# A change to a kernel

A Trainium2 kernel in raw Bass. Each change is traced through the code before it is run; then its result is given, and at the end why.

## The inputs

The reference program's inputs, by name, type and shape:

~~~text
L0_attn_x: float32 [4, 512, 256]
L0_attn_Wx: float32 [512, 256]
L0_attn_Wz: float32 [512, 256]
L0_attn_WB: float32 [8192, 256]
L0_attn_WC: float32 [8192, 256]
L0_attn_Wdt: float32 [64, 256]
L0_attn_Wlam: float32 [64, 256]
L0_attn_Wth: float32 [4096, 256]
L0_attn_A_log: float32 [64]
L0_attn_Bn_w: float32 [128]
L0_attn_Cn_w: float32 [128]
L0_attn_B_bias: float32 [64, 128]
L0_attn_C_bias: float32 [64, 128]
L0_attn_Wout: float32 [256, 512]
L0_ffn_Wr: float32 [64, 256]
L0_ffn_Wg: float32 [64, 256, 96]
L0_ffn_Wu: float32 [64, 256, 96]
L0_ffn_Wd: float32 [64, 96, 256]
~~~

## The kernel

This version passes the check below. Parts that the changes do not touch are left out, as marked.

~~~python
from contextlib import ExitStack
import numpy as np
import concourse.bass as bass
from concourse import mybir
F32 = mybir.dt.float32
F32R = mybir.dt.float32r
ALU = mybir.AluOpType
ACT = mybir.ActivationFunctionType
AX_X = mybir.AxisListType.X
P = 128
BATCH, SEQ, D = 4, 512, 256
SG = 2
KD = D // P
NE, NI, TOPK = 64, 96, 8
GE = 4
GT = GE * NI // P
NG = NE // GE
GW = 3 * GT * D
PIECE = GW // GT
NT = NG * GT
TT = SEQ // P
RT = SG * TT
NU = NT * SG
LAG = SG
NH, HP, NS = 64, 8, 128
NP = NH // 2
CL = 64
NC = SEQ // CL
DIN = NH * HP
KI = DIN // P
UN = 4
PW = 2 * HP
ROWW = 2 * SEQ + NC
BCW, THW = 4 * KD * P, KD * P
EPS_LN, EPS_NORM = 1e-5, 1e-6
MAGIC = 12582912.0
TWO_PI = 6.283185
class Signal:
    def __init__(self, every, ctx, nc, name, ahead=0, unit=1):
        self.sem, self.first, self.unit = ctx.enter_context(nc.semaphore(name)), 1 + ahead, unit
        every.append(self)
    def at(self, n):
        return n * self.unit + self.first
def split_matmul(e, dst, pairs, start, stop):
    n, c, ins = len(pairs) * 3, 0, None
    for (ah, al), (mh, ml) in pairs:
        for a, m in ((ah, mh), (al, mh), (ah, ml)):
            ins = e.matmul(dst, a, m, start=start and c == 0, stop=stop and c == n - 1,
                           skip_group_check=not (start and stop))
            c += 1
    return ins
def build(nc, x_in, w_ffn, w_router, w_bc, w_th, w_x, w_z, w_dtl, w_dth, a_log, w_out, bias_in, norm_w_in,
          sel_ffn_in, ident_in, cst_in, out):
    with ExitStack() as ctx:
        signals = []
        def ev(name, ahead=0):
            return Signal(signals, ctx, nc, name, ahead)
        def arr(name):
            return Signal(signals, ctx, nc, name, unit=16)
        def sb_in(c):
            return lambda name, shape, dt=F32: c.enter_context(nc.sbuf_tensor(name, shape, dt))
        bank = [ctx.enter_context(nc.psum_tensor(f"bank{i}", [P, SEQ], F32)) for i in range(8)]
# ... lines 63 to 73 left out
        CST = {}
# ... lines 75 to 102 left out
        comb_dram = nc.dram_tensor("comb_dram", [NE, 2, SG, SEQ], F32R, kind="Internal").ap().bitcast(F32)
# ... lines 104 to 106 left out
        rot = [sb(f"rot{i}", [P, 4, SEQ]) for i in range(2)]
# ... lines 108 to 118 left out
        st = sb("st", [P, 32 * NC])
        ysb = sb("ysb", [P, TT, DIN])
        decay_t = sb("decay_t", [P, NC, NP, 2])
        rows = sb("rows", [P, ROWW], F32R)
        rrow = sb("rrow", [P, 4, SEQ], F32R)
# ... lines 124 to 136 left out
        one, cum = sb("one", [P, 1]), sb("cum", [P, SEQ])
        ones = one[:, :].to_broadcast([P, SEQ])
        ytmp = cum[0:CL, :]
        afr, rnd = ths, turns
        dth = rot[0][0:NH, 0, :]
        alpha = rot[0][0:NH, 1, :]
        alpha0 = rot[0][0:NH, 2, :]
        dect = rot[0][0:NH, 3, :]
        hrow = rot[1][0:NH, 0:3, :].rearrange("p a b -> p (a b)")[:, 0:ROWW]
        dtk = tmp[:, 0, :].rearrange("p (s t n) -> p s t n", s=2, t=TT)
        lamk = tmp[:, 1, :].rearrange("p (s t n) -> p s t n", s=2, t=TT)
# ... lines 148 to 153 left out
        silu_z = [sqt[:, 0, :], sqt[:, 1, :], sqs[:, 0, :], sqs[:, 1, :]]
        gated = rot[1]
        row_dram = nc.dram_tensor("row_dram", [NP, 4, ROWW], F32R, kind="Internal").ap().bitcast(F32)
        rr_dram = [nc.dram_tensor(f"rr_dram{i}", [2, 8, SEQ], F32R, kind="Internal").ap().bitcast(F32) for i in range(2)]
# ... lines 158 to 170 left out
        PHASES = 2 + SG
        e_xo = ev("e_xo")
        def end_phase(e, n):
            e.drain().then_inc(e_phase.sem, 1)
            e.wait_ge(e_phase.sem, e_phase.at(5 * (n + 1)))
            e.nop(nofuse=True)
        def stream(s):
            if isinstance(s, int):
                return lambda k: xs[:, s, k, :]
            return lambda k: xs[:, bass.ds(s, 1), k, :].rearrange("p a t -> p (a t)")
        e_rb = ev("e_rb")
        LN_TILES = [(xc, sq, xn, xh, xl, std, rstd, bank[2], bank[3]),
# ... lines 183 to 221 left out
        def layernorm_act(e, r, streams, between, split=False):
# ... lines 223 to 229 left out
            between()
            if not split:
                return
            for r, x, xc, sq, xn, h, l, std, rstd, mb, vb in runs:
# ... lines 234 to 237 left out
        def router_pe(e, s, r):
            e.wait_ge(e_xn.sem, e_xn.at(KD * (r + 1)))
            x = (xn, xn1)[s]
            for t in range(TT):
                for k in range(KD):
                    ins = e.matmul(lgb[:, (s * TT + t) * NE:(s * TT + t + 1) * NE], x[:, k, t * P:(t + 1) * P], wr_sb[:, k, :],
                                   start=k == 0, stop=k == KD - 1)
            ins.then_inc(e_lg.sem, 1)
        def comb_pe(e, f):
            e.wait_ge(e_comb.sem, e_comb.at(f + 1))
            e.nop(nofuse=True)
            for s in range(SG):
                for t in range(TT):
                    ins = e.transpose(ctb[s][0:NE, t * P:(t + 1) * P], comb[:, s * TT + t, :], ident[:, :])
            ins.then_inc(e_ct.sem, 1)
        CHAIN = 6
        def router_dve(e, f):
            n = [0]
            def step(ins):
                ins.then_inc(e_chain.sem, 1)
                n[0] += 1
                e.wait_ge(e_chain.sem, e_chain.at(f * CHAIN + n[0]))
                e.nop(nofuse=True)
# ... lines 261 to 278 left out
        def comb_dve(e, f):
            e.wait_ge(e_ch.sem, e_ch.at(f + 1))
            for s in range(SG):
                ins = e.tensor_tensor(comb_l[:, s, :], ctb[s][0:NE, :], comb_h[:, s, :].bitcast(F32), ALU.subtract)
            ins.then_inc(e_cl.sem, 1)
        def router_act(e, f):
            e.wait_ge(e_sub.sem, e_sub.at(f + 1))
            e.activation(ex[:, :, :], lg[:, :, :], ACT.Exp).then_inc(e_ex.sem, 1)
        def comb_act(e, f):
            e.wait_ge(e_ct.sem, e_ct.at(f + 1))
            for s in range(SG):
                ins = e.activation(comb_h[:, s, :], ctb[s][0:NE, :], ACT.Copy)
            ins.then_inc(e_ch.sem, 1)
        def router_sp(e, f):
            e.wait_ge(e_ch.sem, e_ch.at(f + 1))
            e.nop(nofuse=True)
            e.dma_start(comb_dram[:, 0], comb_h[:, :, :].bitcast(F32)).then_inc(a_combw.sem, 16)
            e.wait_ge(e_cl.sem, e_cl.at(f + 1))
            e.nop(nofuse=True)
            e.dma_start(comb_dram[:, 1], comb_l[:, :, :].bitcast(F32)).then_inc(a_combw.sem, 16)
            e.wait_ge(a_combw.sem, a_combw.at(2 * (f + 1)))
            e.nop(nofuse=True)
        DOWNS = NU + LAG
        SPLITS = NG * GT
# ... lines 303 to 306 left out
        def each_group(e, f, body):
            for g in range(2):
                body(g, f * NG + g, 0, True, False)
            with e.Fori(1, NG // 2 - 1) as it:
                for g in range(2):
                    body(g, f * NG + it * 2 + g, it, False, False)
            for g in range(2):
                body(g, f * NG + NG - 2 + g, NG // 2 - 1, False, True)
# ... lines 315 to 317 left out
        def ffn_pe(e, f):
            def down(i, s):
                for m in range(KD):
                    ins = split_matmul(e, acc(s, m)[:, :],
                                       [((wd(w_hi[i // GT], i % GT, m), wd(w_lo[i // GT], i % GT, m)),
                                         (h_hi[hslot(i, s)][:, :], h_lo[hslot(i, s)][:, :]))], False, False)
                ins.then_inc(e_down.sem, 1)
            def group(g, G, it, first, last):
                def gate_up(i, s):
                    u = (G * GT + i) * SG + s
                    x = [(xhs[s][:, k, :], xls[s][:, k, :]) for k in range(KD)]
                    e.wait_ge(e_h.sem, e_h.at(u + 1 - 2))
                    split_matmul(e, gate_bank[s][:, :],
                                          [((wg(w_hi[g], k, i), wg(w_lo[g], k, i)), x[k]) for k in range(KD)], True, True).then_inc(e_g.sem, 1)
                    e.wait_ge(e_h1.sem, e_h1.at(u + 1 - 2))
                    split_matmul(e, up_bank[s][:, :],
                                          [((wu(w_hi[g], k, i), wu(w_lo[g], k, i)), x[k]) for k in range(KD)], True, True).then_inc(e_u.sem, 1)
                for i in range(GT):
                    if i == 0:
                        e.wait_ge(e_wP.sem, e_wP.at(GT * G + 2))
                    if i == 1:
                        e.wait_ge(e_wP.sem, e_wP.at(GT * G + 3))
                    start = first and g == 0 and i == 0
                    if start:
                        for s in range(SG):
# ... lines 343 to 350 left out
                    for s in range(SG):
                        u = (G * GT + i) * SG + s
                        if not start:
                            gate_up(i, s)
                        if i == 0 and s == 0:
                            e.wait_ge(a_comb[g].sem, a_comb[g].at(f * (NG // 2) + it + 1))
                        e.wait_ge(e_silu.sem, e_silu.at(u + 1))
                        e.matmul(gate_bank[s][:, :], sel[:, i, :], comb_rows[g][:, s, :], start=True, stop=True).then_inc(e_cb.sem, 1)
                        if not start:
                            e.wait_ge(e_hl.sem, e_hl.at(u + 1 - LAG))
                            down((g * GT + i - 1) % (2 * GT), s)
# ... lines 362 to 365 left out
        def ffn_start_act(e, f):
            e.wait_ge(a_wraw[0].sem, a_wraw[0].at(f * (NG // 2) + 1))
            for i in range(GT):
                e.activation(piece(w_hi[0], i), piece(w_raw[0], i), ACT.Copy).then_inc(e_wA.sem, 1)
        def ffn_act(e, f):
            def silu(u, s):
                e.wait_ge(e_g.sem, e_g.at(u + 1))
                e.wait_ge(e_h1.sem, e_h1.at(u + 1 - 2))
                e.activation(sg[s][:, :], gate_bank[s][:, :], ACT.Silu).then_inc(e_silu.sem, 1)
            def group(g, G, it, first, last):
                for i in range(GT):
                    for s in range(SG):
                        u = (G * GT + i) * SG + s
                        if first and g == 0 and i == 0:
                            if s == 0:
                                silu(u, 0)
# ... lines 382 to 387 left out
                        e.activation(h_hi[hslot(i, s)][:, :], hf[s][:, :], ACT.Copy).then_inc(e_hh.sem, 1)
                        if s or (last and g):
                            continue
                        nx = 1 - g
# ... lines 392 to 398 left out
        def ffn_pool(e, f):
            def lo(s, i):
                e.tensor_tensor(piece(w_lo[s], i), piece(w_raw[s], i), piece(w_hi[s], i).bitcast(F32), ALU.subtract).then_inc(e_wP.sem, 1)
            for i in range(GT):
                e.wait_ge(e_wA.sem, e_wA.at(f * SPLITS + i + 1))
                lo(0, i)
            def group(g, G, it, first, last):
                if not (last and g):
                    for i in range(GT):
                        e.wait_ge(e_wA.sem, e_wA.at(GT * (G + 1) + i + 1))
                        lo(1 - g, i)
            each_group(e, f, group)
        def ffn_start_dve(e, f):
            for m in range(KD):
                e.memset(wd(w_hi[1], GT - 1, m).bitcast(F32), 0.0)
                e.memset(wd(w_lo[1], GT - 1, m).bitcast(F32), 0.0)
            for sl in range(3 - LAG, 3):
                e.memset(h_hi[sl][:, :].bitcast(F32), 0.0)
                ins = e.memset(h_lo[sl][:, :].bitcast(F32), 0.0)
            ins.then_inc(e_hz.sem, 1)
        def ffn_dve(e, f):
            def group(g, G, it, first, last):
                for i in range(GT):
                    for s in range(SG):
# ... lines 423 to 425 left out
                        e.tensor_tensor(h1[s][:, :], sg[s][:, :], up_bank[s][:, :], ALU.mult).then_inc(e_h1.sem, 1)
                        if first and g == 0 and i == 0 and s == 0:
                            comb_dve(e, f)
                        e.wait_ge(e_cb.sem, e_cb.at(u + 1))
# ... lines 430 to 440 left out
        def ffn_load_sp(e, f):
            for g in range(2):
                e.dma_start(w_raw[g][:, :], w_ffn[g]).then_inc(a_wraw[g].sem, 16)
        def ffn_sp(e, f):
            def group(g, G, it, first, last):
                e.wait_ge(e_cb.sem, e_cb.at(SG * GT * (G - 1)))
                n = it * 2 + g
                src = comb_dram[n * GE:(n + 1) * GE] if isinstance(n, int) else comb_dram[bass.ds(n * GE, GE), :, :, :]
                e.dma_start(comb_rows[g][:, :, :].bitcast(F32), src.rearrange("n h s t -> (n h) s t")).then_inc(a_comb[g].sem, 16)
                if not last:
                    e.wait_ge(e_wP.sem, e_wP.at(GT * (G + 1)))
                    e.dma_start(w_raw[g][:, :], w_ffn[bass.ds(n + 2, 1), :, :].rearrange("a p c -> (a p) c")).then_inc(a_wraw[g].sem, 16)
            each_group(e, f, group)
        ffn_streams = [stream(s) for s in range(SG)]
        def ffn_begin_pe(e, f, r):
            layernorm_pe(e, r, ffn_streams)
            for s in range(SG):
                router_pe(e, s, r + s)
            e.wait_ge(e_xl.sem, e_xl.at(KD * SG * (f + 1)))
        def ffn_begin_act(e, f, r):
            layernorm_act(e, r, ffn_streams, lambda: ffn_start_act(e, f), True)
        def ffn_begin_dve(e, f, r):
            layernorm_dve(e, r, ffn_streams, lambda: ffn_start_dve(e, f), f)
# ... lines 464 to 467 left out
        e_th, e_dtb, e_ths, e_tu, e_cum = ev("e_th", 1), ev("e_dtb"), ev("e_ths"), ev("e_tu"), ev("e_cum")
        e_rnd, e_nfr, e_afr, e_cs = ev("e_rnd"), ev("e_nfr"), ev("e_afr"), ev("e_cs")
        e_rB, e_rC, e_aB, e_xb, e_xcc = ev("e_rB"), ev("e_rC", 2), ev("e_aB"), ev("e_xb"), ev("e_xcc")
        e_t, e_R, e_D, e_xw, e_xp = ev("e_t", 6), ev("e_R"), ev("e_D"), ev("e_xw"), ev("e_xp")
# ... lines 472 to 476 left out
        W = [bank[4], bank[5], bank[6], bank[7]]
        XBANK = [bank[0], bank[1]]
        SSB, YB = bank[2], bank[3]
        pair_w = lambda w, i, k: w[:, (i * KD + k) * P:(i * KD + k + 1) * P]
        xn_k = [xn[:, k, 0:SEQ] for k in range(KD)]
        y4 = lambda a: a.rearrange("p (k h d) -> p k h d", k=NC, h=2 * UN)
        xbanks = [bank[3], W[3], W[0], W[1]]
        def prep_pe(e, b, r):
            def inner(t):
                for k in range(KD):
                    ins = e.matmul(xbanks[t][:, :], xn[:, k, t * P:(t + 1) * P], wx_sb[:, k, :], start=k == 0, stop=k == KD - 1)
                ins.then_inc(e_p2.sem, 1)
# ... lines 489 to 507 left out
            e.nop(nofuse=True)
            for k in range(NC):
                ins = e.matmul(W[2][CL:P, k * CL:(k + 1) * CL], dect[:, k * CL:(k + 1) * CL], ident[0:NH, 0:NH],
                               start=True, stop=True)
            ins.then_inc(e_p5.sem, 1)
            A_pe(e, b * NP + 2, 2, b * (NP // 2) + 2)
        def prep_act(e, b):
# ... lines 515 to 541 left out
            e.wait_ge(e_p5.sem, e_p5.at(b + 1))
            src = W[2][CL:P, :].rearrange("p (k a q) -> p k q a", k=NC, a=2)
            e.activation(decay_t[CL:P, :, :, :], src, ACT.Copy).then_inc(e_p3.sem, 1)
        PREP_STEPS = 10
        e_pd, e_pu, e_p6 = ev("e_pd"), ev("e_pu"), ev("e_p6")
        sp_e, sp_u, sp_l = rot[1][:, 0:2, :], rot[1][:, 2:4, :], btr
        hm, tm = (lambda a: a[0:NH, 0, :]), (lambda a: a[:, 1, :])
        tok = lambda a, s: a[:, 1, (s - 1) * TT * NH:s * TT * NH].rearrange("p (t n) -> p t n", t=TT)
        steps_of = lambda s: W[1 + s][:, :].rearrange("p (t n) -> p t n", t=TT)[:, :, 0:NH]
        tail_of = lambda s: W[1 + s][:, :].rearrange("p (t n) -> p t n", t=TT)[:, :, NH:]
        def prep_dve(e, b):
            n = [0]
            def step(ins):
                ins.then_inc(e_pd.sem, 1)
                n[0] += 1
                e.wait_ge(e_pd.sem, e_pd.at(b * PREP_STEPS + n[0]))
            starts = lambda a: a.rearrange("p (k c) -> p k c", k=NC)[:, :, 0:1]
            e.memset(st_in[:, :], 0.0)
            e.memset(one[:, :], 1.0)
# ... lines 561 to 583 left out
            e.memset(hrow[:, 2 * SEQ:2 * SEQ + 1], 0.0)
            ends = dect.rearrange("p (k c) -> p k c", k=NC)[:, 0:NC - 1, CL - 1]
            e.tensor_copy(hrow[:, 2 * SEQ + 1:ROWW], ends).then_inc(e_p4.sem, 1)
            e.wait_ge(e_p3.sem, e_p3.at(3 * b + 2))
# ... lines 588 to 602 left out
        def attn_load_sp(e, b):
            for s in range(2):
                e.dma_start(th_raw[s][:, :], w_th[s]).then_inc(a_th[s].sem, 16)
                e.dma_start(wb_raw[s][:, :], w_bc[s]).then_inc(a_wb[s].sem, 16)
            for dst, src in ((wx_sb, w_x), (wdtl_sb, w_dtl), (wdth_sb, w_dth),
                             (bias, bias_in), (norm_w, norm_w_in), (neg_a, a_log)):
                e.dma_start(dst[:], src).then_inc(a_aw.sem, 16)
        def early_sp(e, b):
            for i in range(2):
                e.wait_ge(e_pj.sem, e_pj.at(4 * (b * NP + 1 + i)))
                e.nop(nofuse=True)
                e.dma_start(wb_raw[i][:, :], w_bc[2 + i]).then_inc(a_wb[i].sem, 16)
        def prep_sp(e, b):
            for hl, src, evt in ((0, hrow_hi, (e_p3, 3 * b + 2)), (1, hrow_lo, (e_p4b, b + 1))):
# ... lines 617 to 619 left out
                for a in range(2):
                    r = slice(a * NP, (a + 1) * NP)
                    e.dma_start(row_dram[:, 2 * a + hl, 0:SEQ], src[r, 0:SEQ]).then_inc(a_roww.sem, 16)
                    e.dma_start(row_dram[:, 2 * a + hl, 2 * SEQ:ROWW], src[r, 2 * SEQ:ROWW]).then_inc(a_roww.sem, 16)
# ... lines 624 to 631 left out
        def T_pe(e, m, j, cnt):
            e.wait_ge(a_th[j % 2].sem, a_th[j % 2].at(cnt))
            e.wait_ge(e_bt.sem, e_bt.at(2 * (m - 2)))
            for k in range(KD):
                ins = e.matmul(W[2][:, :], pair_w(th_raw[j % 2], 0, k), xn_k[k], start=k == 0, stop=k == KD - 1)
            ins.then_inc(e_th.sem, 1)
            e.wait_ge(e_H.sem, e_H.at(m - 2))
            r = slice(32 * (j % 4), 32 * (j % 4) + 4)
            e.matmul(W[3][:, :], row_sel[r, :], rows[r, 0:SEQ], start=True, stop=True).then_inc(e_dtb.sem, 1)
        def T_dve1(e, m, j):
            e.wait_ge(e_ths.sem, e_ths.at(m + 1))
            e.wait_ge(e_dtb.sem, e_dtb.at(m + 1))
            e.wait_ge(e_nfr.sem, e_nfr.at(m))
            e.tensor_tensor(turns[:, :], ths[:, :], W[3][:, :], ALU.mult).then_inc(e_tu.sem, 1)
            e.wait_ge(e_tu.sem, e_tu.at(m + 1))
            e.tensor_tensor_scan(cum[:, :], ones, turns[:, :], 0.0, ALU.mult, ALU.add).then_inc(e_cum.sem, 1)
        def T_dve2(e, m, j):
            e.wait_ge(e_rnd.sem, e_rnd.at(m + 1))
            e.wait_ge(e_cs.sem, e_cs.at(m))
            e.wait_ge(e_cum.sem, e_cum.at(m + 1))
            e.scalar_tensor_tensor(nfr[:, :], rnd[:, :], MAGIC, cum[:, :], ALU.subtract, ALU.subtract).then_inc(e_nfr.sem, 1)
        def T_act1(e, m, j):
            e.wait_ge(e_th.sem, e_th.at(m + 1))
            e.wait_ge(e_tu.sem, e_tu.at(m))
            e.wait_ge(e_cs.sem, e_cs.at(m))
            e.activation(ths[:, :], W[2][:, :], ACT.Copy, scale=float(1 / (2 * np.pi))).then_inc(e_ths.sem, 1)
        def T_act2(e, m, j):
            e.wait_ge(e_cum.sem, e_cum.at(m + 1))
            e.wait_ge(e_nfr.sem, e_nfr.at(m))
            e.activation(rnd[:, :], cum[:, :], ACT.Identity, bias=magic[:, 0:1]).then_inc(e_rnd.sem, 1)
        def T_act3(e, m, j):
            e.wait_ge(e_nfr.sem, e_nfr.at(m + 1))
            e.wait_ge(e_t.sem, e_t.at(2 * (m - 1)))
            e.activation(afr[:, :], nfr[:, :], ACT.Abs).then_inc(e_afr.sem, 1)
            e.activation(sn[j % 2][:, :], nfr[:, :], ACT.Sin, scale=-TWO_PI)
            e.wait_ge(e_afr.sem, e_afr.at(m + 1))
            e.activation(cs[j % 2][:, :], afr[:, :], ACT.Sin, scale=-TWO_PI, bias=half_pi[:, 0:1]).then_inc(e_cs.sem, 1)
        def A_pe(e, m, j, cnt, parts=range(4)):
            if parts[0] == 0:
                e.wait_ge(a_wb[j % 2].sem, a_wb[j % 2].at(cnt))
            for i in parts:
                e.wait_ge(e_X.sem, e_X.at(4 * m + i - 1))
                for k in range(KD):
                    ins = e.matmul(XBANK[i % 2][:, :], pair_w(wb_raw[j % 2], i, k), xn_k[k], start=k == 0, stop=k == KD - 1)
                ins.then_inc(e_pj.sem, 1)
        def ss_pe(e, m, j):
            if j % 2 == 0:
                e.wait_ge(e_sr.sem, e_sr.at(m // 2 if isinstance(m, int) else m >> 1))
            for ty in range(2):
                e.wait_ge(e_sqs.sem, e_sqs.at(2 * m + ty + 1))
                c = (j % 2) * 2 + ty
                e.matmul(SSB[:, :], one_hot[:, 6 - 2 * c:6 - 2 * c + P], sqs[:, ty, :],
                         start=c == 0, stop=c == 3, skip_group_check=True).then_inc(e_ssm.sem, 1)
        def A_act(e, m, j, parts=range(4)):
            if parts[0] == 0:
                e.wait_ge(e_t.sem, e_t.at(2 * (m - 3)))
            for i in parts:
                e.wait_ge(e_pj.sem, e_pj.at(4 * m + i + 1))
                e.activation(xbc[j % 4][:, i, :], XBANK[i % 2][:, :], ACT.Copy)
                if i % 2 == 0:
                    e.wait_ge(e_sqs.sem, e_sqs.at(2 * m + i // 2))
                e.activation(sqt[:, i % 2, :], XBANK[i % 2][:, :], ACT.Square).then_inc(e_X.sem, 1)
        def A_pool(e, m, types=range(2)):
            for ty in types:
                e.wait_ge(e_X.sem, e_X.at(4 * m + 2 * ty + 2))
                e.wait_ge(e_ssm.sem, e_ssm.at(2 * (m - 1) + ty + 1))
                e.tensor_tensor(sqs[:, ty, :], sqt[:, 0, :], sqt[:, 1, :], ALU.add).then_inc(e_sqs.sem, 1)
        def R_act(e, gm):
            e.wait_ge(e_ssm.sem, e_ssm.at(4 * (gm + 1)))
            e.wait_ge(a_r1.sem, a_r1.at(gm))
            e.activation(stdr, SSB[0:8, :], ACT.Sqrt, scale=1.0 / NS, bias=eps_nm[0:8, 0:1]).then_inc(e_sr.sem, 1)
        def R_dve(e, gm):
            e.wait_ge(a_r1.sem, a_r1.at(gm + 1))
            e.wait_ge(a_r2.sem, a_r2.at(2 * gm))
            e.reciprocal(rc[:, :], rc_in[:, :]).then_inc(e_rc.sem, 1)
            e.wait_ge(e_rc.sem, e_rc.at(2 * gm + 1))
            e.tensor_copy(rc_hi[:, :], rc[:, :]).then_inc(e_rc.sem, 1)
            e.wait_ge(e_rc.sem, e_rc.at(2 * gm + 2))
            e.tensor_tensor(rc_lo[:, :], rc[:, :], rc_hi[:, :].bitcast(F32), ALU.subtract).then_inc(e_rl.sem, 1)
        e_rc = ev("e_rc")
        def R_sp(e, gm, par, cnt):
            e.wait_ge(e_sr.sem, e_sr.at(gm + 1))
            e.nop(nofuse=True)
            e.wait_ge(e_rl.sem, e_rl.at(gm))
            e.nop(nofuse=True)
            e.dma_start(rc_in[:, :], stdr.rearrange("r (c w) -> r c w", w=32)).then_inc(a_r1.sem, 16)
            e.wait_ge(e_rl.sem, e_rl.at(gm + 1))
            e.nop(nofuse=True)
            for hl, src in ((0, rc_hi), (1, rc_lo)):
                dst = rr_dram[par][hl].rearrange("r (c w) -> (r c) w", w=32)
                e.dma_start(dst, src[:, :].bitcast(F32)).then_inc(a_r2.sem, 16)
            e.wait_ge(a_r2.sem, a_r2.at(2 * (gm + 1)))
            e.nop(nofuse=True)
            e.wait_ge(e_rC.sem, e_rC.at(2 * (gm - 1)))
            e.nop(nofuse=True)
            for a in range(2):
                src = rr_dram[par].rearrange("h (g a) t -> a h g t", a=2)[a]
                e.dma_start(rrow[32 * par + 2 * a:32 * par + 2 * a + 2, :, :].bitcast(F32), src).then_inc(a_rr[par].sem, 16)
        def F_pe(e, n, j, cnt):
            par = (j // 2) % 2
            if j % 2 == 0:
                e.wait_ge(a_rr[par].sem, a_rr[par].at(2 * cnt))
            e.wait_ge(e_M.sem, e_M.at(n - 1))
            r = slice(32 * par, 32 * par + 4)
            for ty, evt in ((0, e_rB), (1, e_rC)):
                e.matmul(W[ty][:, :], row_sel[r, :], rrow[r, (j % 2) * 2 + ty, :], start=True, stop=True).then_inc(evt.sem, 1)
        def F_pe2(e, n, j, with_T):
            e.wait_ge(e_ths.sem, e_ths.at(n + 2 if with_T else n + 1))
            r = slice(32 * j, 32 * j + 4)
            e.matmul(W[2][:, :], row_sel[r, :], rows[r, SEQ:2 * SEQ], start=True, stop=True).then_inc(e_aB.sem, 1)
        def F_dve1(e, n, j):
            e.wait_ge(e_X.sem, e_X.at(4 * (n + 1)))
            for ty, src, dst in ((0, e_rB, e_xb), (1, e_rC, e_xcc)):
                e.wait_ge(src.sem, src.at(n + 1))
                for i in (2 * ty, 2 * ty + 1):
                    ins = e.scalar_tensor_tensor(xbc[j][:, i, :], xbc[j][:, i, :], norm_w[:, i:i + 1], W[ty][:, :], ALU.mult, ALU.mult)
                ins.then_inc(dst.sem, 1)
        def F_dve2(e, n, j):
            p2, dk = j % 2, dks[j % 2]
            e.wait_ge(e_aB.sem, e_aB.at(n + 1))
            e.wait_ge(e_M.sem, e_M.at(n - 1))
            e.tensor_tensor_scan(dk, constant("shift_mask"), W[2][:, :], 0.0, ALU.add, ALU.mult).then_inc(e_D.sem, 1)
            e.wait_ge(e_D.sem, e_D.at(n + 1))
            e.wait_ge(e_xp.sem, e_xp.at(n + 1))
            e.wait_ge(e_S.sem, e_S.at(n - 1))
            dend = dk.rearrange("p (c w) -> p c w", w=CL)[:, :, CL - 1:CL].to_broadcast([P, 2 * TT, PW])
            e.scalar_tensor_tensor(xwp[p2][:, :].rearrange("p (c w) -> p c w", w=PW), dend, constant("last_row"),
                                             x1p[j][:, :].rearrange("p (c w) -> p c w", w=PW), ALU.add, ALU.mult).then_inc(e_xw.sem, 1)
        def F_dve3(e, n, j, q, types):
            if types[0] == 0:
                e.wait_ge(e_xcc.sem, e_xcc.at(n + 1))
                e.wait_ge(e_cs.sem, e_cs.at(n + 1))
                e.wait_ge(e_Y.sem, e_Y.at(n - 1))
                e.wait_ge(e_R.sem, e_R.at(n))
            X, R, c, s = xbc[j], rot[j % 2], cs[j % 2], sn[j % 2]
            for ty in types:
                bias_of = lambda i: bias[:, bass.ds(q, 1) if not isinstance(q, int) else slice(q, q + 1), i:i + 1].rearrange("p a c -> p (a c)")
                for o, i, f in ((R[:, 2 * ty, :], 2 * ty, c), (tmp[:, 2 * ty, :], 2 * ty + 1, s),
                                (R[:, 2 * ty + 1, :], 2 * ty, s), (tmp[:, 2 * ty + 1, :], 2 * ty + 1, c)):
                    ins = e.scalar_tensor_tensor(o, X[:, i, :], bias_of(i), f[:, :], ALU.add, ALU.mult)
                ins.then_inc(e_t.sem, 1)
        def F_pool(e, n, j, types):
            R = rot[j % 2]
            for ty in types:
                e.wait_ge(e_t.sem, e_t.at(2 * n + ty + 1))
                e.tensor_tensor(R[:, 2 * ty, :], R[:, 2 * ty, :], tmp[:, 2 * ty, :], ALU.subtract)
                ins = e.tensor_tensor(R[:, 2 * ty + 1, :], R[:, 2 * ty + 1, :], tmp[:, 2 * ty + 1, :], ALU.add)
            if ty == 1:
                ins.then_inc(e_R.sem, 1)
        def XP_pool(e, n, j, q):
            e.wait_ge(e_Y.sem, e_Y.at(n - 3))
            mask = constant("chunk_mask").rearrange("p (c k d) -> p c k d", c=2 * TT, k=2)
            for dst, src in ((x1p, x1), (x2p, x2)):
                v = src[:, bass.ds(2 * q, 2) if not isinstance(q, int) else slice(2 * q, 2 * q + 2), :, :]
                v = v.rearrange("p a t d -> p (a t) d").unsqueeze(2).to_broadcast([P, 2 * TT, 2, HP])
                ins = e.tensor_tensor(dst[j % 4][:, :].rearrange("p (c k d) -> p c k d", c=2 * TT, k=2), v, mask, ALU.mult)
            ins.then_inc(e_xp.sem, 1)
        def K1_pe(e, p, j, with_F, with_T):
            R = rot[j % 2]
            e.wait_ge(e_R.sem, e_R.at(p + 1))
            e.wait_ge(e_tu.sem, e_tu.at(p + 1 + with_F + with_T))
            e.nop(nofuse=True)
            for a in range(2):
                if a and with_F:
                    e.wait_ge(e_xb.sem, e_xb.at(p + 2))
                    e.nop(nofuse=True)
                dst, h = W[3 if a == 0 else 0], slice(CL * a, CL * a + CL)
                for k in range(NC):
                    o = dst[CL * (k % 2):CL * (k % 2) + CL, CL * (k // 2):CL * (k // 2) + CL]
                    for eo in range(2):
                        ins = e.matmul(o, R[h, eo, CL * k:CL * k + CL], R[h, 2 + eo, CL * k:CL * k + CL],
                                       start=eo == 0, stop=eo == 1)
            ins.then_inc(e_G.sem, 1)
            for eo in range(2):
                if with_F:
                    e.wait_ge((e_xcc, e_D)[eo].sem, (e_xcc, e_D)[eo].at(p + 2))
                for t in range(TT):
                    ins = e.transpose(W[1 + eo][:, t * P:(t + 1) * P], R[:, eo, t * P:(t + 1) * P], ident[:, :])
                ins.then_inc(e_bte.sem, 1)
        def K_act(e, p, j):
            for eo in range(2):
                e.wait_ge(e_bte.sem, e_bte.at(2 * p + eo + 1))
                e.wait_ge(e_S.sem, e_S.at(p))
                e.activation(btr[:, eo, :], W[1 + eo][:, :], ACT.Copy).then_inc(e_bt.sem, 1)
        def K_dve1(e, p, j):
            e.wait_ge(e_G.sem, e_G.at(p + 1))
            e.wait_ge(e_D.sem, e_D.at(p + 1))
            e.wait_ge(e_Y.sem, e_Y.at(p))
            half, dk = slice(0, SEQ // 2), dks[j % 2]
            for a in range(2):
                g, c = W[3 if a == 0 else 0][:, half], slice(a * SEQ // 2, (a + 1) * SEQ // 2)
                e.tensor_tensor(m1[:, c], g, dk[:, c], ALU.mult)
                ins = e.tensor_tensor(m2[:, c], g, constant("diag_mask")[:, c], ALU.mult)
            ins.then_inc(e_M.sem, 1)
        def K2_pe(e, p, j):
            e.wait_ge(e_bt.sem, e_bt.at(2 * (p + 1)))
            e.wait_ge(e_xw.sem, e_xw.at(p + 1))
            e.wait_ge(e_M.sem, e_M.at(p + 1))
            xw = xwp[j % 2][:, :].rearrange("p (a t w) -> p a t w", a=2, t=TT)
            S = W[3]
            for eo in range(2):
                for t in range(TT):
                    nk = 2 if t < TT - 1 else 1
                    o = S[:, eo * 128:(eo + 1) * 128].rearrange("p (a d k) -> p a k d", a=2, d=HP)[:, :, 2 * t + 1:2 * t + 1 + nk, :]
                    i = xw[:, :, t, :].rearrange("p a (k d) -> p a k d", k=2)[:, :, 0:nk, :]
                    e.matmul(o, btr[:, eo, t * P:(t + 1) * P], i, start=True, stop=True)
            r = slice(32 * j, 32 * j + 4)
            ends = rows[r, 2 * SEQ:ROWW].unsqueeze(1).to_broadcast([4, 32, NC])
            e.matmul(S[:, 256:512].rearrange("p (c k) -> p c k", k=NC), row_sel[r, :], ends, start=True, stop=True).then_inc(e_S.sem, 1)
        def K_dve2(e, p, j):
            e.wait_ge(e_S.sem, e_S.at(p + 1))
            e.wait_ge(e_Y.sem, e_Y.at(p))
            v = lambda a: a.rearrange("p (c k) -> p c k", k=NC)[:, :, 1:NC]
            e.tensor_tensor(v(st_in[:, :]), v(W[3][:, 0:256]),
                                      constant("head_mask").rearrange("p (c k) -> p c k", k=NC - 1), ALU.mult).then_inc(e_sm.sem, 1)
            e.wait_ge(e_sm.sem, e_sm.at(p + 1))
            e.tensor_tensor_scan(st[:, :], W[3][:, 256:512], st_in[:, :], 0.0, ALU.mult, ALU.add).then_inc(e_H.sem, 1)
        def Y_pe(e, p, j, yev):
            if j == 0:
                e.wait_ge(e_yev.sem, e_yev.at(yev))
            R, y, hist = rot[j % 2], YB[:, :].rearrange("p (k w) -> p k w", k=NC), st[:, :].rearrange("p (o w k) -> p o w k", o=2, k=NC)
            c16 = slice(PW * j, PW * j + PW)
            c4 = lambda a: a.rearrange("p (c k d) -> p c k d", k=2, d=HP)
            for a in range(2):
                for t in range(TT):
                    o = y[0:CL, 2 * t:2 * t + 2, PW * j + HP * a:PW * j + HP * a + HP]
                    for n, (m, x) in enumerate(((m1, x1p), (m2, x2p))):
                        e.matmul(o, m[:, (a * TT + t) * CL:(a * TT + t + 1) * CL], c4(x[j][:, :])[:, a * TT + t],
                                 start=n == 0, stop=n == 1)
            e.wait_ge(e_H.sem, e_H.at(p + 1))
            for k in range(NC):
                for eo in range(2):
                    ins = e.matmul(y[CL:P, k, c16], R[:, 2 + eo, CL * k:CL * k + CL], hist[:, eo, :, k], start=eo == 0, stop=eo == 1)
            ins.then_inc(e_Y.sem, 1)
        def Y_dve(e, p, q4, n):
            e.wait_ge(e_Y.sem, e_Y.at(p + 1))
            if isinstance(q4, int):
                dec, cols = decay_t[CL:P, :, q4:q4 + UN, :], slice(q4 * PW, (q4 + UN) * PW)
            else:
                dec, cols = decay_t[CL:P, :, bass.ds(q4, UN), :], bass.ds(q4 * PW, UN * PW)
            dec = dec.rearrange("p k q a -> p k (q a)").unsqueeze(3).to_broadcast([CL, NC, 2 * UN, HP])
            e.tensor_tensor(y4(ytmp), y4(YB[CL:P, :]), dec, ALU.mult).then_inc(e_ym.sem, 1)
            e.wait_ge(e_ym.sem, e_ym.at(n + 1))
            for h in range(2):
                of = lambda a: a.rearrange("p (t h w) -> p t h w", t=TT, h=2)[:, :, h, :]
                ins = e.tensor_tensor(ysb[h * CL:(h + 1) * CL, :, cols], of(ytmp), of(YB[0:CL, :]), ALU.add)
            ins.then_inc(e_yev.sem, 1)
        e_ym = ev("e_ym")
        def in_turn(j, first, last):
            T = not (last and j == UN - 1)
            A = not last or j == 0
            SS = not last or j <= 1
            RG = j % 2 == 1 and not (last and j == 3)
            K = not (first and j == 0)
            return T, A, SS, RG, K
        def turn_pe(e, b, it, first, last):
            N, Q, NB = b * NP + it * UN, it * UN, NP // UN
            for j in range(UN):
                n, q, p, jp = N + j, Q + j, N + j - 1, (j - 1) % UN
                T, A, SS, RG, K = in_turn(j, first, last)
                ac = b * (NP // 2) + it * 2 + (j + 3) // 2 + 1
                if first and j == 1:
                    e.wait_ge(e_D.sem, e_D.at(n))
                if T:
                    e.wait_ge(a_rows[(j + 1) % 4].sem, a_rows[(j + 1) % 4].at(b * NB + it + 1 + (j == 3)))
                    T_pe(e, n + 1, j + 1, b * (NP // 2) + it * 2 + (j + 1) // 2 + 1)
                if A:
                    A_pe(e, n + 3, j + 3, ac, [0])
                F_pe(e, n, j, b * NB + it + 1)
                F_pe2(e, n, j, T)
                if A:
                    A_pe(e, n + 3, j + 3, ac, [1])
                if SS:
                    ss_pe(e, n + 2, j)
                if last and j >= 2:
                    z_pe(e, b, j - 2)
                if K:
                    K1_pe(e, p, jp, True, T)
                if A:
                    A_pe(e, n + 3, j + 3, ac, [2])
                if K:
                    K2_pe(e, p, jp)
                if A:
                    A_pe(e, n + 3, j + 3, ac, [3])
                if K:
                    Y_pe(e, p, jp, b * NB + it)
        def turn_act(e, b, it, first, last):
            N, Q, NB = b * NP + it * UN, it * UN, NP // UN
            for j in range(UN):
                n, q, p, jp = N + j, Q + j, N + j - 1, (j - 1) % UN
                T, A, SS, RG, K = in_turn(j, first, last)
                gm = b * (NP // 2) + it * 2 + j // 2
                if T:
                    T_act1(e, n + 1, j + 1)
                if A:
                    A_act(e, n + 3, j + 3, [0])
                if T:
                    T_act2(e, n + 1, j + 1)
                if RG:
                    R_act(e, gm + 1)
                if A:
                    A_act(e, n + 3, j + 3, [1])
                if K:
                    K_act(e, p, jp)
                if T:
                    T_act3(e, n + 1, j + 1)
                if last and j >= 2:
                    z_act(e, b, j - 2)
                if A:
                    A_act(e, n + 3, j + 3, [2, 3])
        def turn_pool(e, b, it, first, last):
            N, Q, NB = b * NP + it * UN, it * UN, NP // UN
            for j in range(UN):
                n, q, p, jp = N + j, Q + j, N + j - 1, (j - 1) % UN
                T, A, SS, RG, K = in_turn(j, first, last)
                gm = b * (NP // 2) + it * 2 + j // 2
                if A:
                    A_pool(e, n + 3, [0])
                if T:
                    XP_pool(e, n + 1, j + 1, q + 1)
                F_pool(e, n, j, [0])
                if A:
                    A_pool(e, n + 3, [1])
                F_pool(e, n, j, [1])
        def turn_dve(e, b, it, first, last):
            N, Q, NB = b * NP + it * UN, it * UN, NP // UN
            for j in range(UN):
                n, q, p, jp = N + j, Q + j, N + j - 1, (j - 1) % UN
                T, A, SS, RG, K = in_turn(j, first, last)
                gm = b * (NP // 2) + it * 2 + j // 2
                if j == 1 and not first:
                    Y_dve(e, n - 2, q - 1 - UN, b * NB + it - 1)
                if T:
                    T_dve1(e, n + 1, j + 1)
                F_dve1(e, n, j)
                F_dve2(e, n, j)
                if T:
                    T_dve2(e, n + 1, j + 1)
                early = last and j >= 1
                if early:
                    F_dve3(e, n, j, q, [0])
                if K:
                    K_dve1(e, p, jp)
                if not early:
                    F_dve3(e, n, j, q, [0])
                if RG:
                    R_dve(e, gm + 1)
                if K:
                    if last and j >= 2:
                        F_dve3(e, n, j, q, [1])
                    K_dve2(e, p, jp)
                if not (last and j >= 2):
                    F_dve3(e, n, j, q, [1])
        def turn_sp(e, b, it, first, last):
            N, Q, NB = b * NP + it * UN, it * UN, NP // UN
            for j in range(UN):
                n, q, p, jp = N + j, Q + j, N + j - 1, (j - 1) % UN
                T, A, SS, RG, K = in_turn(j, first, last)
                gm = b * (NP // 2) + it * 2 + j // 2
                if not (last and j >= 2):
                    e.wait_ge(e_S.sem, e_S.at(n - 1))
                    e.nop(nofuse=True)
                    s = (j + 2) % 4
                    src = row_dram[q + 2] if isinstance(q, int) else row_dram[bass.ds(q + 2, 1)].rearrange("a r w -> (a r) w")
                    e.dma_start(rows[32 * s:32 * s + 4, :].bitcast(F32), src).then_inc(a_rows[s].sem, 16)
                if not (last and j >= 1):
                    e.wait_ge(e_th.sem, e_th.at(n + 2))
                    e.nop(nofuse=True)
                    src = w_th[q + 3] if isinstance(q, int) else w_th[bass.ds(q + 3, 1)].rearrange("a p w -> (a p) w")
                    e.dma_start(th_raw[(j + 1) % 2][:, :], src).then_inc(a_th[(j + 1) % 2].sem, 16)
                if not last:
                    e.wait_ge(e_pj.sem, e_pj.at(4 * (n + 3)))
                    e.nop(nofuse=True)
                    src = w_bc[q + 4] if isinstance(q, int) else w_bc[bass.ds(q + 4, 1)].rearrange("a p w -> (a p) w")
                    e.dma_start(wb_raw[j % 2][:, :], src).then_inc(a_wb[j % 2].sem, 16)
                if RG:
                    R_sp(e, gm + 1, (j // 2 + 1) % 2, b * NB + it + 1)
        def pairs_pe(e, b):
            N, NB, G = b * NP, NP // UN, b * (NP // 2)
            e.wait_ge(e_p3.sem, e_p3.at(3 * b + 3))
            e.wait_ge(e_x12.sem, e_x12.at(b + 1))
            e.wait_ge(a_rows[0].sem, a_rows[0].at(b * NB + 1))
            T_pe(e, N, 0, G + 1)
            e.wait_ge(e_tu.sem, e_tu.at(N + 1))
            turn_pe(e, b, 0, True, False)
            with e.Fori(1, NB - 1) as it:
                turn_pe(e, b, it, False, False)
            turn_pe(e, b, NB - 1, False, True)
            p, j = N + NP - 1, UN - 1
            z_pe(e, b, 2)
            K1_pe(e, p, j, False, False)
            K2_pe(e, p, j)
            z_pe(e, b, 3)
            Y_pe(e, p, j, 0)
        def pairs_act(e, b):
            N, NB, G = b * NP, NP // UN, b * (NP // 2)
            R_act(e, G)
            A_act(e, N + 2, 2)
            T_act1(e, N, 0)
            T_act2(e, N, 0)
            T_act3(e, N, 0)
            turn_act(e, b, 0, True, False)
            with e.Fori(1, NB - 1) as it:
                turn_act(e, b, it, False, False)
            turn_act(e, b, NB - 1, False, True)
            p, j = N + NP - 1, UN - 1
            K_act(e, p, j)
            z_act(e, b, 2)
            z_act(e, b, 3)
        def pairs_pool(e, b):
            N, NB, G = b * NP, NP // UN, b * (NP // 2)
            A_pool(e, N)
            A_pool(e, N + 1)
            e.wait_ge(e_x12.sem, e_x12.at(b + 1))
            XP_pool(e, N, 0, 0)
            A_pool(e, N + 2)
            turn_pool(e, b, 0, True, False)
            with e.Fori(1, NB - 1) as it:
                turn_pool(e, b, it, False, False)
            turn_pool(e, b, NB - 1, False, True)
        def pairs_dve(e, b):
            N, NB, G = b * NP, NP // UN, b * (NP // 2)
            R_dve(e, G)
            T_dve1(e, N, 0)
            T_dve2(e, N, 0)
            turn_dve(e, b, 0, True, False)
            with e.Fori(1, NB - 1) as it:
                turn_dve(e, b, it, False, False)
            turn_dve(e, b, NB - 1, False, True)
            p, j = N + NP - 1, UN - 1
            K_dve1(e, p, j)
            K_dve2(e, p, j)
            Y_dve(e, p, NP - UN, b * NB + NB - 1)
        def pairs_sp(e, b):
            N, NB, G = b * NP, NP // UN, b * (NP // 2)
            R_sp(e, G, 0, b * NB + 1)
            e.wait_ge(e_th.sem, e_th.at(N + 1))
            e.nop(nofuse=True)
            e.dma_start(th_raw[0][:, :], w_th[2]).then_inc(a_th[0].sem, 16)
            turn_sp(e, b, 0, True, False)
            with e.Fori(1, NB - 1) as it:
                turn_sp(e, b, it, False, False)
            turn_sp(e, b, NB - 1, False, True)
            e.wait_ge(e_t.sem, e_t.at(2 * (N + NP - 3)))
            e.nop(nofuse=True)
            e.dma_start(wz_sb, w_z).then_inc(a_tw.sem, 16)
            e.dma_start(wo_sb, w_out).then_inc(a_tw.sem, 16)
        def z_pe(e, b, f):
            e.wait_ge(a_tw.sem, a_tw.at(2 * (b + 1)))
            if f >= 2:
                e.wait_ge(e_sz.sem, e_sz.at(KI * b + f - 1))
            for k in range(KD):
                ins = e.matmul(XBANK[f % 2][:, :], wz_sb[:, k, f * P:(f + 1) * P], xn[:, k, 0:SEQ], start=k == 0, stop=k == KD - 1)
            ins.then_inc(e_z.sem, 1)
        def z_act(e, b, f):
            e.wait_ge(e_ssm.sem, e_ssm.at(2 * (b + 1) * NP))
            e.wait_ge(e_z.sem, e_z.at(KI * b + f + 1))
            e.activation(silu_z[f], XBANK[f % 2][:, :], ACT.Silu).then_inc(e_sz.sem, 1)
        def tail_pe(e, b):
            e.wait_ge(e_sz.sem, e_sz.at(KI * (b + 1)))
            e.wait_ge(e_yev.sem, e_yev.at((b + 1) * (NP // UN)))
            for f in range(KI):
                for t in range(TT):
                    ins = e.transpose(bank[f][:, t * P:(t + 1) * P], ysb[:, t, f * P:(f + 1) * P], ident[:, :])
                ins.then_inc(e_yT.sem, 1)
            e.wait_ge(e_gt.sem, e_gt.at(KI * (b + 1)))
            for m in range(KD):
                for f in range(KI):
                    ins = e.matmul(bank[4 + m][:, :], wo_sb[:, f, m * P:(m + 1) * P], gated[:, f, :], start=f == 0, stop=f == KI - 1)
                ins.then_inc(e_o.sem, 1)
        def tail_dve(e, b, s):
            e.wait_ge(e_Y.sem, e_Y.at((b + 1) * NP))
            for f in range(KI):
                e.wait_ge(e_sz.sem, e_sz.at(KI * b + f + 1))
                e.wait_ge(e_yT.sem, e_yT.at(KI * b + f + 1))
                e.tensor_tensor(gated[:, f, :], silu_z[f], bank[f][:, :], ALU.mult).then_inc(e_gt.sem, 1)
            for m in range(KD):
                e.wait_ge(e_o.sem, e_o.at(KD * b + m + 1))
                e.tensor_tensor(stream(s)(m), stream(s)(m), bank[4 + m][:, :], ALU.add)
        NCONST = 4
        LNS = 3 * SG
        seq_of = lambda a, n: a[bass.ds(n, 1), :, :, :].rearrange("a p k t -> (a p) k t")
        block = ctx.enter_context(nc.Block())
        def start_signals(e, n):
            for v in signals[n::5]:
                e.sem_inc(v.sem, v.first)
        @block.tensor
        def _(e):
# ... lines 1120 to 1231 left out
def feature_major(w):
    return np.ascontiguousarray(w.reshape(-1, P, w.shape[1]).transpose(1, 0, 2))
def arrays_of(a):
    x = a["L0_attn_x"].transpose(0, 2, 1).reshape(BATCH, KD, P, SEQ).transpose(0, 2, 1, 3)
    groups = []
    for n in range(NG):
        s = slice(n * GE, (n + 1) * GE)
        g, u = (a[w][s].transpose(1, 0, 2).reshape(KD, P, GT * P).transpose(1, 0, 2).reshape(P, -1)
                for w in ("L0_ffn_Wg", "L0_ffn_Wu"))
        d = a["L0_ffn_Wd"][s].reshape(GT, P, D).transpose(1, 0, 2).reshape(P, -1)
        groups.append(np.concatenate([g, u, d], axis=1))
    def tiles(w, eo):
        w = w.reshape(NP, 2, -1, eo, D).transpose(0, 3, 4, 1, 2).reshape(NP, eo, KD, P, P)
        return w.transpose(0, 3, 1, 2, 4)
# ... lines 1246 to 1249 left out
    nw = np.concatenate([np.tile(a[w].reshape(NS // 2, 2), (2, 1)) for w in ("L0_attn_Bn_w", "L0_attn_Cn_w")], axis=1)
# ... lines 1251 to 1260 left out
    last = (p % CL == CL - 1).astype(np.float32)[:, None]
    head = (p[:, None, None, None, None] // CL == np.arange(2)[None, None, :, None, None]) * np.ones((P, 2, 2, HP, NC - 1))
    chunk = (p[:, None, None, None] // CL == np.arange(2)[None, None, :, None]) * np.ones((P, 2 * TT, 2, HP))
    row_sel = ((p[:, None] % 32) // 2 == p[None] // CL) * np.ones((P, P))
# ... lines 1265 to 1286 left out
def kernel(**inputs):
    import concourse.bacc as bacc
    from concourse.bass_utils import run_bass_kernel_spmd
    arrays = arrays_of({k: np.asarray(v) for k, v in inputs.items()})
    nc = bacc.Bacc("TRN2", target_bir_lowering=False, num_devices=1)
    args = [nc.dram_tensor(n, v.shape, mybir.dt.from_np(v.dtype), kind="ExternalInput").ap() for n, v in arrays.items()]
    out = nc.dram_tensor("out_x", (BATCH, P, KD, SEQ), F32, kind="ExternalOutput").ap()
    build(nc, *args, out)
    r = run_bass_kernel_spmd(nc, [arrays], core_ids=[0])
    got = r.results[0]["out_x"]
    return np.ascontiguousarray(got.transpose(0, 3, 2, 1).reshape(BATCH, SEQ, D))
~~~

## The check

Each version is built for the chip and then run in the instruction-level simulator with its race detector on. The run must end, and the outputs must be finite and agree with the reference within bounds. A version can fail by a data race, a semaphore race, a deadlock, NaN or inf, wrong values, a read of memory that it has not written, or a refusal by the build. The simulator fills memory that was never written with NaN and refuses most reads of bytes that still belong to an earlier tile. The race detector takes semaphore waits and drains, with what follows from them, as order. Queue order serves between TensorE's matmuls and transposes, except in the row-tile case below; on another engine it does not order a compute instruction's write after an earlier compute instruction's read, whatever the distance. It also counts as data races, when nothing orders them, two engines on one PSUM bank and 32-partition quadrant, reads included; two matmuls from different row tiles of one tiling mode into one bank and quadrant; and two Pool instructions in which different Q7 cores both read or both write the same 16 partitions, the cores being counted from each operand's start partition. A wait on an engine's compute instruction covers its earlier compute instructions. Most reads of SBUF or PSUM bytes last written under another tensor's name are refused, padding included.

## Change 1, to the kernel above

~~~diff
--- before.py
+++ after.py
@@ -846,11 +846,10 @@
                                       constant("head_mask").rearrange("p (c k) -> p c k", k=NC - 1), ALU.mult).then_inc(e_sm.sem, 1)
             e.wait_ge(e_sm.sem, e_sm.at(p + 1))
             e.tensor_tensor_scan(st[:, :], W[3][:, 256:512], st_in[:, :], 0.0, ALU.mult, ALU.add).then_inc(e_H.sem, 1)
-        def Y_pe(e, p, j, yev):
+        def Y1_pe(e, p, j, yev):
             if j == 0:
                 e.wait_ge(e_yev.sem, e_yev.at(yev))
-            R, y, hist = rot[j % 2], YB[:, :].rearrange("p (k w) -> p k w", k=NC), st[:, :].rearrange("p (o w k) -> p o w k", o=2, k=NC)
-            c16 = slice(PW * j, PW * j + PW)
+            y = YB[:, :].rearrange("p (k w) -> p k w", k=NC)
             c4 = lambda a: a.rearrange("p (c k d) -> p c k d", k=2, d=HP)
             for a in range(2):
                 for t in range(TT):
@@ -858,6 +857,9 @@
                     for n, (m, x) in enumerate(((m1, x1p), (m2, x2p))):
                         e.matmul(o, m[:, (a * TT + t) * CL:(a * TT + t + 1) * CL], c4(x[j][:, :])[:, a * TT + t],
                                  start=n == 0, stop=n == 1)
+        def Y2_pe(e, p, j):
+            R, y, hist = rot[j % 2], YB[:, :].rearrange("p (k w) -> p k w", k=NC), st[:, :].rearrange("p (o w k) -> p o w k", o=2, k=NC)
+            c16 = slice(PW * j, PW * j + PW)
             e.wait_ge(e_H.sem, e_H.at(p + 1))
             for k in range(NC):
                 for eo in range(2):
@@ -890,13 +892,18 @@
                 n, q, p, jp = N + j, Q + j, N + j - 1, (j - 1) % UN
                 T, A, SS, RG, K = in_turn(j, first, last)
                 ac = b * (NP // 2) + it * 2 + (j + 3) // 2 + 1
+                Y = not (first and j < 2)
                 if first and j == 1:
                     e.wait_ge(e_D.sem, e_D.at(n))
                 if T:
                     e.wait_ge(a_rows[(j + 1) % 4].sem, a_rows[(j + 1) % 4].at(b * NB + it + 1 + (j == 3)))
                     T_pe(e, n + 1, j + 1, b * (NP // 2) + it * 2 + (j + 1) // 2 + 1)
+                if Y:
+                    Y1_pe(e, n - 2, (j - 2) % UN, b * NB + it)
                 if A:
                     A_pe(e, n + 3, j + 3, ac, [0])
+                if Y:
+                    Y2_pe(e, n - 2, (j - 2) % UN)
                 F_pe(e, n, j, b * NB + it + 1)
                 F_pe2(e, n, j, T)
                 if A:
@@ -913,8 +920,6 @@
                     K2_pe(e, p, jp)
                 if A:
                     A_pe(e, n + 3, j + 3, ac, [3])
-                if K:
-                    Y_pe(e, p, jp, b * NB + it)
         def turn_act(e, b, it, first, last):
             N, Q, NB = b * NP + it * UN, it * UN, NP // UN
             for j in range(UN):
@@ -959,14 +964,14 @@
                 n, q, p, jp = N + j, Q + j, N + j - 1, (j - 1) % UN
                 T, A, SS, RG, K = in_turn(j, first, last)
                 gm = b * (NP // 2) + it * 2 + j // 2
-                if j == 1 and not first:
-                    Y_dve(e, n - 2, q - 1 - UN, b * NB + it - 1)
                 if T:
                     T_dve1(e, n + 1, j + 1)
                 F_dve1(e, n, j)
                 F_dve2(e, n, j)
                 if T:
                     T_dve2(e, n + 1, j + 1)
+                if j == 1 and not first:
+                    Y_dve(e, n - 2, q - 1 - UN, b * NB + it - 1)
                 early = last and j >= 1
                 if early:
                     F_dve3(e, n, j, q, [0])
@@ -1019,10 +1024,13 @@
             turn_pe(e, b, NB - 1, False, True)
             p, j = N + NP - 1, UN - 1
             z_pe(e, b, 2)
+            Y1_pe(e, p - 1, j - 1, 0)
+            Y2_pe(e, p - 1, j - 1)
             K1_pe(e, p, j, False, False)
             K2_pe(e, p, j)
             z_pe(e, b, 3)
-            Y_pe(e, p, j, 0)
+            Y1_pe(e, p, j, 0)
+            Y2_pe(e, p, j)
         def pairs_act(e, b):
             N, NB, G = b * NP, NP // UN, b * (NP // 2)
             R_act(e, G)
~~~

### Trace

1. The hunks, in diff order.
   - `Y_pe` is cut into `Y1_pe` (the e_yev wait when j == 0, then the m1/x1p and m2/x2p matmuls into YB = bank[3], partitions 0:64) and `Y2_pe` (the e_H wait, then the rot/st matmuls into YB partitions 64:128, e_Y increment).
   - `turn_pe`: adds flag `Y`; Y1 and Y2 of pair n-2 now sit around `A_pe(..., [0])`, after T_pe and before F_pe.
   - `turn_pe`: the old call for pair n-1 at the end of the turn is removed.
   - `turn_dve`: `Y_dve` at j == 1 moves from before `T_dve1` to after `T_dve2`. It touches YB, `ytmp`, ysb, e_ym, e_yev.
   - `pairs_pe`: the epilogue gets Y for p-1 before K1, and Y for p after z_pe 3.

2. Number of Y calls per batch: NP = 32. In the first trip `not (first and j < 2)` gives j = 2, 3, hence pairs 0 and 1. Trip it = 1 gives pairs 2 to 5, and the last trip (it = 7, N = 28) gives 26 to 29. The epilogue gives 30 and 31. That is 32 e_Y increments in pair order, so each `e_Y.at(...)` still means the same pair.

3. Does Y1 still find m1 and x1p ready? Y1 has no e_M wait of its own. K2_pe(n-2) ran on the same PE queue in turn n-1 and contains `e.wait_ge(e_M.sem, e_M.at(p + 1))` and the e_xw wait. F_dve2 waited `e_xp.at(n + 1)` before raising e_xw. Both operands are therefore written. For pair 30 in the epilogue, K2_pe(30) stands in the last turn. Ready in every trip.

4. Can those operands be overwritten before the delayed Y reads them?
   - m1/m2: K_dve1(n-1) waits `e_Y.at(p)`, p = n-1, meaning pairs through n-2 are done.
   - st and st_in: K_dve2(n-1) waits the same value.
   - rot[j % 2]: F_dve3(n) waits `e_Y.at(n - 1)`, again pairs through n-2.
   - x1p: XP_pool(n+1) reuses the slot of n-3 and waits `e_Y.at(n - 2)`.
   All four protections are counts of Y completions, so the later issue delays the writers and exposes nothing.

5. The removed Y_pe also carried an e_H wait that later PE writes to W[3] = bank[7] could lean on. T_pe(n+1) has `e_H.at(m - 2)` = at(n-1), covering H through n-2. The last trip at j = 3 has no T_pe, but Y2(n-2) waits `e_H.at(n - 1)` before K1_pe writes W[3]. In the epilogue Y2(30) waits e_H.at(31) (b = 0) before K1_pe(31). Closed by Y2's own wait.

6. Does the new order make a cycle? At j = 1 of trip 1 (b = 0), n = 5: PE does T_pe(6), waiting e_H.at(4), which K_dve2(3) supplied in turn 4. Y1(3) has slot 3, no e_yev wait. Y2(3) waits e_H.at(4), then F_pe(5) follows. DVE runs T_dve1(6), F_dve1(5), F_dve2(5), T_dve2(6), then Y_dve(3) waiting e_Y.at(4). F_dve1 already needs F_pe(5), issued behind Y2(3), so Y_dve blocks on nothing new. T_dve2's e_rnd comes from T_act2, which needs only e_cum and an older e_nfr. At j = 2, Y1(4) with slot 0 waits `e_yev.at(1)`, which that Y_dve supplies without needing Y(4). No cycle. In the last trip, K_dve1(30) waits for Y(29), issued at the top of turn 31, before K1_pe(30).

7. YB between engines: Y_dve reads bank[3] after e_Y covers the whole group, and the next group's first write waits e_yev in Y1 with j == 0. The quoted pair keeps TensorE and VectorE apart in that bank. XBANK is banks 0 and 1, so A_pe between Y1 and Y2 does not interleave accumulation groups in bank[3]; each Y group opens and closes consecutively.

8. Y_dve's scratch: `ytmp = cum[0:CL, :]`. The moved block now follows T_dve2, which does `e.scalar_tensor_tensor(nfr[:, :], rnd[:, :], MAGIC, cum[:, :], ...)` with `.then_inc(e_nfr.sem, 1)`. Y_dve's first write is `e.tensor_tensor(y4(ytmp), y4(YB[CL:P, :]), dec, ALU.mult)`, over all 512 columns of cum partitions 0 to 63. What orders that write after T_dve2's read?
   - T_dve2's waits (e_rnd, e_cs, e_cum) precede its read. They order the scan's write and ScalarE's read in T_act2 against Y_dve, but not T_dve2's own read.
   - Between the two stands only `e.wait_ge(e_Y.sem, e_Y.at(p + 1))`. With n = 5 this is Y(3).
   - Y(3) on PE hangs on T_pe(6), e_H(3) and earlier items. None follows e_nfr for pair 6: T_act3(6) consumes that, and its e_cs goes to later F_dve3(6). So e_Y does not imply that the T_dve2 read is finished.
   - The e_ym wait comes after the write. No drain is present.
   The check states that queue order on VectorE does not order a write after an earlier read. The Trainium skill's VectorE page likewise warns that the flush after each op is a start-to-start gap and no data-visibility fence.

9. Was the old place covered? There the preceding cum reader was T_dve2(n) of turn j = 0. Between them K_dve2 has `e.wait_ge(e_sm.sem, e_sm.at(p + 1))`, a wait on a later VectorE instruction, which covers the earlier read. On the other side, T_dve1's `e_tu.at(m + 1)` wait covers Y_dve's ytmp reads before the scan writes cum. The move lost the first cover; the second still serves the next pair's T_dve1. The epilogue Y_dve stands after K_dve2 and keeps its cover.

10. Frequency: the branch `j == 1 and not first` runs in trips 1 to 7, and T is true at j == 1 even when last, so each such trip has the pair. First occurrence is trip 1 of batch pass 0, cum partitions 0 to 63.

11. Weighing: the PE split and its delayed position hold under the e_Y, e_H, e_M and e_yev counts, and no deadlock or semaphore disorder appeared. The unordered write of ytmp after T_dve2's read of cum is there on every schedule and depends on no left-out line. Its values may well come out right, but the race detector is expected to report it first.

Verdict before the run: it fails with a data race (chance of passing: 4 in 100).

### Result

The version failed with a data race.

~~~text
RaceCondition: Single-core race (core 0)
WRITE(cum) without proper synchronization with prior op READ(cum) which is DVE instruction #506, but this WRITE is only synchronized with DVE instructions through #504.
Prior Instruction I-9192 : DVE TensorScalarPtr wait:S[e_cum]>=R[DVE_tmp_9099] out=[dt.float32@nfr_set:[[512, 128], [1, 512]]] in=[dt.float32@turns_set:[[512, 128], [1, 512]], 12582912, dt.float32@cum_set:[[512, 128], [1, 512]]] op0=AluOpType.subtract reverse0=False op1=AluOpType.subtract reverse1=False apply_transpose=False is_tensor_scalar_addr=False is_scalar_tensor_tensor=True is_tensor_tensor_scan=False negate_second_output=False  update:S[e_nfr]++1
Current Instruction I-9194 : DVE TensorTensor out=[dt.float32@cum_set:[[512, 64], [1, 512]]] in=[dt.float32@bank3_set+32768:[[512, 64], [1, 512]], dt.float32@decay_t_set:R[DVE_tmp_9203][[512, 64], [64, 8], [1, 8], [0, 8]]] op=AluOpType.mult  update:S[e_ym]++1
~~~

## Trying a fix

Step 8 found this. READ(cum), #506, is `T_dve2`, I-9192, updating e_nfr; WRITE(cum), I-9194, is `Y_dve`'s ytmp product, updating e_ym and synchronized only through #504. Before the moved call, a wait must count e_nfr through pair n + 1, hence `at(n + 2)`.

~~~diff
--- before.py
+++ after.py
@@ -972,4 +972,5 @@
                     T_dve2(e, n + 1, j + 1)
                 if j == 1 and not first:
+                    e.wait_ge(e_nfr.sem, e_nfr.at(n + 2))
                     Y_dve(e, n - 2, q - 1 - UN, b * NB + it - 1)
                 early = last and j >= 1
~~~

`T_dve2(n + 1)` raises e_nfr to its count for n + 2, always just before this wait, since T is true at j == 1. So its cum read is complete before ytmp is written, and no cycle arises. The epilogue call keeps the e_sm cover. The remaining risk is a second fault from the delayed Y calls, perhaps through a left-out alias; the printed e_Y, e_H and e_yev counts speak against one. Chance of passing: 88 in 100.

The patched version passed the check.

The run confirms that one `e_nfr` wait before the moved `Y_dve` is enough for the check, with the delayed Y matmuls kept; the patched version was not run on a chip. The patch cures the fault: the wait counts exactly the `T_dve2` that reads `cum`.

## Why change 1 failed

The deciding rule is the check's: outside TensorE, queue order does not order a compute instruction's write after an earlier compute instruction's read. Before the change, the `e_sm` wait in `K_dve2` stood between the previous turn's `T_dve2` and the write of `ytmp`.

Harm on a chip is not run and unclear: the Trainium skill's VectorE page measures stale read-after-write, not a write overtaking a read.

The trace in hindsight. Step 8 decided it: it named the read in `T_dve2`, the write through `ytmp`, and the missing `e_nfr` dependency behind `e_Y`. Step 9 named the right former cover, the `e_sm` wait.

A false statement, without effect on the result: step 6 says T_act2 "needs only e_cum and an older e_nfr". On the ScalarE queue `A_act(e, n + 3, j + 3, [0])` stands ahead of it and waits `e_pj`, raised by an `A_pe` issued after Y1(n-2). At j = 1 Y1 uses slot 3 and has no e_yev wait, so no cycle follows.

The patched version keeps the delayed PE order and passes, which settles the deadlock and e_Y count doubts for the check.

To carry over. When a block that writes an aliased scratch buffer moves past other work on an engine other than TensorE, list the readers of every alias it now follows, and check that a semaphore wait or a drain before the write implies that each of those reads is complete. The wait may be on a later compute instruction of the reader's engine, as the `e_sm` wait was.
